# A change to a kernel

A Trainium2 kernel in raw Bass. Each change is traced through the code before it is run; then its result is given, and at the end why.

## The inputs

The reference program's inputs, by name, type and shape:

~~~text
x: float32 [2, 512, 128]
ctx_512: float32 [2, 77, 64]
L0_attn_Wqkv_w: float32 [128, 128]
L0_attn_Wqkv_b: float32 [128]
L0_attn_U: float32 [8, 32]
L0_attn_Wo_w: float32 [128, 128]
L0_xattn_Wq: float32 [128, 128]
L0_xattn_Wkv: float32 [256, 64]
L0_xattn_Wo: float32 [128, 128]
L0_ffn_w1: float32 [8, 352, 128]
L0_ffn_w2: float32 [8, 128, 352]
L0_ffn_w3: float32 [8, 352, 128]
L0_ffn_new_w1: float32 [1, 352, 128]
L0_ffn_new_w2: float32 [1, 128, 352]
L0_ffn_new_w3: float32 [1, 352, 128]
L0_ffn_gate_weight: float32 [8, 128]
L0_ffn_new_gate_weight: float32 [1, 128]
L0_ffn_gate_bias: float32 [1]
L1_attn_W_dt: float32 [128, 128]
L1_attn_b_dt: float32 [128]
L1_attn_W_B: float32 [16, 128]
L1_attn_W_C: float32 [16, 128]
L1_attn_D_param: float32 [128]
L1_attn_A_log: float32 [128, 16]
L1_attn_gamma: float32 [128]
L1_attn_beta: float32 [128]
L1_xattn_Wq: float32 [128, 128]
L1_xattn_bq: float32 [128]
L1_xattn_Wk: float32 [64, 128]
L1_xattn_bk: float32 [128]
L1_xattn_Wv: float32 [64, 128]
L1_xattn_bv: float32 [128]
L1_xattn_Wo: float32 [128, 128]
L1_xattn_bo: float32 [128]
L1_ffn_g1: float32 [128]
L1_ffn_g2: float32 [128]
L1_ffn_wq: float32 [128, 1024]
L1_ffn_wk: float32 [128, 256]
L1_ffn_wv: float32 [128, 256]
L1_ffn_wo: float32 [1024, 128]
L1_ffn_router_w: float32 [128, 8]
L1_ffn_router_b: float32 [8]
L1_ffn_w1: float32 [8, 128, 256]
L1_ffn_w2: float32 [8, 128, 256]
L1_ffn_w3: float32 [8, 256, 128]
L2_attn_WQ: float32 [128, 128]
L2_attn_bQ: float32 [128]
L2_attn_WK: float32 [128, 128]
L2_attn_bK: float32 [128]
L2_attn_WV: float32 [128, 128]
L2_attn_bV: float32 [128]
L2_attn_WO: float32 [128, 128]
L2_attn_bO: float32 [128]
L2_attn_WQr: float32 [8, 16]
L2_attn_WKr: float32 [8, 16]
L2_xattn_Wq: float32 [128, 1024]
L2_xattn_Wk: float32 [64, 1024]
L2_xattn_Wv: float32 [64, 1024]
L2_xattn_Wo: float32 [1024, 128]
L2_xattn_bo: float32 [128]
L2_ffn_router_weight: float32 [32, 128]
L2_ffn_router_bias: float32 [32]
L2_ffn_gate_w: float32 [32, 64, 128]
L2_ffn_up_w: float32 [32, 64, 128]
L2_ffn_down_w: float32 [32, 128, 64]
L2_ffn_shared_gate_w: float32 [128, 128]
L2_ffn_shared_up_w: float32 [128, 128]
L2_ffn_shared_down_w: float32 [128, 128]
L3_attn_proj: float32 [16, 8, 32]
L3_attn_w_qkv: float32 [384, 128]
L3_attn_w_out: float32 [128, 128]
L3_attn_b_out: float32 [128]
L3_attn_gamma: float32 [128]
L3_attn_beta: float32 [128]
L3_attn_w1: float32 [512, 128]
L3_attn_b1: float32 [512]
L3_attn_w2: float32 [128, 512]
L3_attn_b2: float32 [128]
L3_xattn_ln1_g: float32 [128]
L3_xattn_ln1_b: float32 [128]
L3_xattn_ln2_g: float32 [128]
L3_xattn_ln2_b: float32 [128]
L3_xattn_a1_wq: float32 [16, 128, 32]
L3_xattn_a1_wk: float32 [16, 128, 32]
L3_xattn_a1_wv: float32 [16, 128, 32]
L3_xattn_a1_li1_w: float32 [512, 128]
L3_xattn_a1_li1_b: float32 [128]
L3_xattn_a1_lnx_g: float32 [128]
L3_xattn_a1_lnx_b: float32 [128]
L3_xattn_a1_lny_g: float32 [128]
L3_xattn_a1_lny_b: float32 [128]
L3_xattn_a1_ln3_g: float32 [128]
L3_xattn_a1_ln3_b: float32 [128]
L3_xattn_a1_li2_w: float32 [128, 512]
L3_xattn_a1_li2_b: float32 [512]
L3_xattn_a1_li3_w: float32 [512, 128]
L3_xattn_a1_li3_b: float32 [128]
L3_xattn_a2_wq: float32 [16, 128, 32]
L3_xattn_a2_wk: float32 [16, 64, 32]
L3_xattn_a2_wv: float32 [16, 64, 32]
L3_xattn_a2_li1_w: float32 [512, 128]
L3_xattn_a2_li1_b: float32 [128]
L3_xattn_a2_lnx_g: float32 [128]
L3_xattn_a2_lnx_b: float32 [128]
L3_xattn_a2_lny_g: float32 [64]
L3_xattn_a2_lny_b: float32 [64]
L3_xattn_a2_ln3_g: float32 [128]
L3_xattn_a2_ln3_b: float32 [128]
L3_xattn_a2_li2_w: float32 [128, 512]
L3_xattn_a2_li2_b: float32 [512]
L3_xattn_a2_li3_w: float32 [512, 128]
L3_xattn_a2_li3_b: float32 [128]
L3_ffn_W_r: float32 [128, 128]
L3_ffn_W_k: float32 [128, 128]
L3_ffn_W_v: float32 [128, 128]
L3_ffn_mu_r: float32 [128]
L3_ffn_mu_k: float32 [128]
~~~

## The kernel

This version passes the check below. Parts that the changes do not touch are left out, as marked.

~~~python
import itertools
from collections import namedtuple
from contextlib import ExitStack
import numpy as np
import concourse.bass as bass
from concourse import mybir
from concourse.alu_op_type import AluOpType as ALU
ACT = mybir.ActivationFunctionType
F32 = mybir.dt.float32
BF16 = mybir.dt.bfloat16
U32 = mybir.dt.uint32
AX_X = mybir.AxisListType.X
P = 128
B, S = 2, 512
TOK = B * S
NT = TOK // P
ST = S // P
# ... lines 18 to 21 left out
ROUND = 1.5 * 2.0 ** 23
class Signal:
    def __init__(self, sem):
        self.sem, self.base, self.sent = sem, 0, 0
    def up(self, n=1):
        self.sent += n
        return self.sem
    def at(self, n):
        return self.base + n
def width(pack):
    return sum(cols for _, _, cols in MATRICES[pack])
# ... lines 33 to 41 left out
    def big2(self, a, n):
        return self.big[1][:, a:a + n]
# ... lines 44 to 51 left out
        at = 0
# ... lines 53 to 58 left out
        memory, at = self.memories[pack]
# ... lines 60 to 76 left out
    s.base = s.sent
    return s
def seq(eng, step, ins):
    ins.then_inc(step.up(), 1)
    eng.wait_ge(step.sem, step.sent)
# ... lines 82 to 128 left out
    dve_step = counter(c, "dve_step")
# ... lines 130 to 163 left out
def act_copy(c, dst, bias=None, scale=1.0, func=None):
# ... lines 165 to 167 left out
        return c.nc.scalar.activation(dst, bank, func or ACT.Identity, bias=0.0 if bias is None else bias, scale=scale)
    return emit
def dve_copy(c, dst, bias=None, row=None):
# ... lines 171 to 177 left out
def halves(c, products, rows, dst, bias=None, first="act"):
    other = "dve" if first == "act" else "act"
    out = []
    for half, who in ((0, first), (1, other)):
# ... lines 182 to 185 left out
Norm = namedtuple("Norm", "out eps rms second rows plain turned plain_turned", defaults=(1e-5, False, None, None, None, (), None))
Front = namedtuple("Front", "src dst bf make", defaults=(False, None))
def product_of(c, srcT, w, n=1):
    return lambda t: [(srcT[:, i, t * P:(t + 1) * P], w[:, i * P:(i + 1) * P]) for i in range(n)]
def turned_back(c, srcT):
    return product_of(c, srcT.unsqueeze(1), c.ident[:])
def copy_scaled(c, eng, dst, src, g, b):
    if g is None:
        return eng.tensor_copy(dst, src)
    if b is None:
        return eng.tensor_scalar(dst, src, g, None, ALU.mult)
    return eng.tensor_scalar(dst, src, g, b, ALU.mult, ALU.add)
class Norms:
    SUM, FRONT, TURNED = (2, 3), (4, 5), (0, 1, 6, 7)
    def __init__(self, c, product, steps, base=None, row=None, total=None, front=None, weigh=None, store=None, sums=None,
                 turned=None, fronts=None, by_halves=False):
        self.c, self.product, self.steps, self.front, self.weigh, self.store = c, product, steps, front, weigh, store
# ... lines 203 to 209 stand in the diff
        self.front_ready, self.front_act, self.front_dve, self.sum_ready, self.stats_ready, self.rstd_ready, self.shift_ready = (
            counter(c, name(x)) for x in ("front_ready", "front_act", "front_dve", "sum_ready", "stats_ready", "rstd_ready", "shift_ready"))
        self.norm_ready, self.turned_ready, self.plain_act, self.plain_dve, self.plain_turned = (counter(c, name(x)) for x in (
            "norm_ready", "turned_ready", "plain_act", "plain_dve", "plain_turned"))
        self.step = counter(c, name("norm_step"))
    def place(self, i, half):
        return half * len(self.steps) + i if self.by_halves else 2 * i + half
    def source(self, i, t):
# ... lines 218 to 241 stand in the diff
            heads_done(pe, 0)
        if self.front:
            self.turn_front(pe, 0)
            yield
            pe.wait_ge(self.front_dve.sem, self.front_dve.at(1))
        yield from self.add_up(pe, 0)
    def leave(self):
        self.FRONT, self.TURNED = (4, 6), (0, None, 6, None)
        if not self.front:
            self.SUM = (2, 5)
        return self
# ... lines 253 to 255 left out
    def product_second(self, pe):
        if self.front:
            pe.wait_ge(self.front_act.sem, self.front_act.at(1))
        yield from self.add_up(pe, 1)
    def leave_second(self, summed=False):
# ... lines 261 to 268 stand in the diff
        self.own_sum(dve, 0)
        for i, s in enumerate(self.steps):
            self.own_stats(dve, i, 0)
            if s is self.final and (self.front or self.by_halves):
# ... lines 273 to 279 stand in the diff
        for i in range(len(self.steps)):
            if i:
                self.own_stats(dve, i, 1)
# ... lines 283 to 289 stand in the diff
        if heads_done:
            heads_done(pe, 1)
        self.front_second(pe)
        for _ in self.product_second(pe):
            pass
        for pair in range(NT // 2 if final.turned else 0):
            self.turn_pair(pe, pair)
        for half in range(2 if final.plain_turned is not None else 0):
            done = self.plain_dve if half else self.plain_act
            pe.wait_ge(done.sem, done.at(1))
# ... lines 300 to 302 left out
    def turn_pair(self, pe, pair):
        c = self.c
        pe.wait_ge(self.norm_ready.sem, self.norm_ready.at(pair + 1))
        for k in range(2):
            last = c.nc.tensor.transpose(c.bank[self.TURNED[pair]][:, k * P:(k + 1) * P], self.final.out[:, 2 * pair + k, :], c.ident[:])
        last.then_inc(self.turned_ready.up(), 1)
    def move_pair(self, queue, eng, pair):
        c = self.c
        queue.wait_ge(self.turned_ready.sem, self.turned_ready.at(pair + 1))
        for dst, g, b in self.final.turned:
            d, src = dst[:, 2 * pair * P:2 * (pair + 1) * P], c.bank[self.TURNED[pair]][:, 0:2 * P]
            if eng is c.nc.vector:
                copy_scaled(c, eng, d, src, g, b)
            elif g is None:
# ... lines 317 to 331 stand in the diff
                last = scalar.copy(d, src)
            else:
                last = scalar.activation(d, src, ACT.Identity, bias=0.0 if b is None else b, scale=g)
        last.then_inc(self.moved.up(), 1)
# ... lines 336 to 356 left out
    def turn_plain(self, pe, half):
        c, done = self.c, self.plain_dve if half else self.plain_act
        pe.wait_ge(done.sem, done.at(1))
# ... lines 360 to 362 left out
    def move_plain(self, queue, copy, half):
        queue.wait_ge(self.plain_turned.sem, self.plain_turned.at(half + 1))
        copy(self.final.plain_turned[:, half * S:(half + 1) * S], self.c.bank[self.FRONT[half]][:, :])
    def scale(self, i, t):
# ... lines 367 to 381 stand in the diff
        for t in self.tiles(half):
            last = vector.bn_stats(c.stats[:, t, :], self.source(i, t))
        seq(dve, step, last)
        for t in self.tiles(half):
            last = vector.bn_aggr(mv[:, t, :], c.stats[:, t, :])
        seq(dve, step, last)
        var = mv[:, ts, 1]
        if s.rms:
            seq(dve, step, vector.tensor_tensor(mv[:, ts, 0], mv[:, ts, 0], mv[:, ts, 0], ALU.mult))
            seq(dve, step, vector.tensor_tensor(var, var, mv[:, ts, 0], ALU.add))
        if s.second is None:
            vector.tensor_scalar(var, var, s.eps, None, ALU.add).then_inc(self.stats_ready.up(), 1)
        else:
            vector.tensor_scalar(c.spread[:, half, 0, :], var, s.eps, None, ALU.add)
            vector.tensor_scalar(c.spread[:, half, 1, :], var, 1.0 + s.second, s.eps * s.second, ALU.mult, ALU.add).then_inc(
                self.stats_ready.up(), 1)
        if s.rows:
            for t in self.tiles(half):
                last = vector.scalar_tensor_tensor(out=s.out[:, t, :], in0=self.source(i, t), scalar=mv[:, t, 0:1], in1=s.rows[0],
                                                   op0=ALU.subtract, op1=ALU.mult)
            seq(dve, step, last)
    def own_norm(self, dve, i, half):
        c, s, step = self.c, self.steps[i], self.step
        vector, mv = c.nc.vector, c.mv
        dve.wait_ge(self.rstd_ready.sem, self.rstd_ready.at(self.place(i, half) + 1))
        if s.plain is not None and (half == 0 or s is not self.final):
            vector.scalar_tensor_tensor(out=c.shift[:, half, :], in0=mv[:, half * ST:(half + 1) * ST, 0], scalar=-1.0,
                                        in1=c.both[:, half, 0, :], op0=ALU.mult, op1=ALU.mult).then_inc(self.shift_ready.up(), 1)
        for t in self.tiles(half):
            if s.rows:
                b = s.rows[1] if len(s.rows[1].shape) == 2 else s.rows[1][:, t, :]
                last = vector.scalar_tensor_tensor(out=s.out[:, t, :], in0=s.out[:, t, :], scalar=self.scale(i, t), in1=b,
                                                   op0=ALU.mult, op1=ALU.add)
            elif s.rms:
                last = vector.tensor_scalar(s.out[:, t, :], self.source(i, t), self.scale(i, t), None, ALU.mult)
            else:
                last = vector.tensor_scalar(s.out[:, t, :], self.source(i, t), mv[:, t, 0:1], self.scale(i, t), ALU.subtract, ALU.mult)
            if s is self.final and t % 2:
# ... lines 420 to 429 stand in the diff
                    heads_done(dve, 0)
                self.front.make(dve, self.step, 0).then_inc(self.front_made.up(), 1)
            dve.wait_ge(self.front_ready.sem, self.front_ready.at(1))
            vector.tensor_copy(self.front.dst[:, 0:S], self.front_bank(0)[:, 0:S]).then_inc(self.front_dve.up(), 1)
    def dve_rest(self, dve, heads_done=None):
        c, final, n = self.c, self.final, len(self.steps)
        vector = c.nc.vector
        if self.front and self.front.make:
            if heads_done:
                heads_done(dve, 1)
            self.front.make(dve, self.step, 1).then_inc(self.front_made.up(), 1)
        for half in range(2):
# ... lines 442 to 458 left out
    def powers(self, pool):
        for i in range(len(self.steps)):
            for half in range(2):
                self.power(pool, i, half)
    def powers_of(self, pool, half):
        for i in range(len(self.steps)):
            self.power(pool, i, half)
    def power(self, pool, i, half):
        c, ts = self.c, slice(half * ST, (half + 1) * ST)
        pool.wait_ge(self.stats_ready.sem, self.stats_ready.at(self.place(i, half) + 1))
        if self.steps[i].second is None:
            power = c.nc.gpsimd.tensor_tensor(c.rstd[:, ts], c.mv[:, ts, 1], c.minus_half[:, 0:ST], ALU.pow)
        else:
            power = c.nc.gpsimd.tensor_tensor(c.both[:, half], c.spread[:, half], c.minus_half[:, 0:2 * ST].rearrange("p (z t) -> p z t", z=2),
                                              ALU.pow)
        power.then_inc(self.rstd_ready.up(), 1)
    def act_rest(self, act):
        c, final = self.c, self.final
# ... lines 477 to 487 left out
        for pair in range(3 if final.turned else 0):
# ... lines 489 to 518 left out
def row_attention(c, key_tiles, dk, queries, keys, vop, scale, Y, mask=None, projections=(), needs=None, finish=None, defer=False,
                  prior=None, early=0, late=0, ones=None, loads=(), dense=0, pace=1):
# ... lines 521 to 527 stand in the diff
    W = P // HB
    turned = dk == 8
    M = dk + 1 if turned else dk
    nkt, klen, pairs, NEP = len(key_tiles), sum(key_tiles), HB // 2, 4
    groups = [(b, k) for b in range(B) for k in range(HEADS // HB)]
    NG = len(groups)
    R = NG * nkt
    packed = ST * klen <= S
    units = [(j, tl) for tl in ([list(range(ST))] if packed else [[t] for t in range(ST)]) for j in range(HB)]
    U = len(units)
    per_round, NU = U // nkt, U * NG
    halved = HB == 2
    added_up = halved and nkt > 1
# ... lines 541 to 544 left out
    turn_after = 4 if added_up else 3
    later = turn_after + (2 if nkt > 1 else 1)
    RING = [c.bank[0], c.bank[1], c.bank[7]] if turned else [c.bank[0], c.bank[1]]
    NR = len(RING)
# ... lines 549 to 551 left out
    MX = c.MX[:, :, 0:HB]
    NM = c.NM.rearrange("p z t (j r) -> p z t j r", j=HB)
    (ring_ready, ring_free, negmax_ready, score_ready, exp_ready, value_ready, out_moved, inverse_ready, masked_ready, cleared, room_cleared,
     projected, project_free, dve_step, added, den_ready, den_moved, ones_ready) = (counter(c, n) for n in (
         "ring_ready", "ring_free", "negmax_ready", "score_ready", "exp_ready", "value_ready", "out_moved", "inverse_ready",
         "masked_ready", "cleared", "room_cleared", "projected", "project_free", "dve_step", "added", "den_ready", "den_moved", "ones_ready"))
    filled, emptied = itertools.count(), itertools.count()
# ... lines 559 to 568 left out
    def summed(r):
        return r // batch_rounds if 0 <= r < R and r % batch_rounds == batch_rounds - 1 else None
# ... lines 571 to 585 left out
        _, rows, cols = projections[n][:3]
        return c.bank[project_banks[n]][0:rows, 0:cols]
    def project(pe, n):
        products, _, _, _, after = projections[n]
# ... lines 590 to 654 left out
        pair = r * pairs + j // 2
# ... lines 656 to 715 left out
    def turn_sums(pe, s):
# ... lines 717 to 722 left out
        if n >= NR:
            pe.wait_ge(ring_free.sem, ring_free.at(n - NR + 1))
        for t in range(ST):
            last = nc.tensor.transpose(RING[n % NR][:, t * P:(t + 1) * P], OT[:, s % 2, t * P:(t + 1) * P], c.ident[:])
        last.then_inc(ring_ready.up(), 1)
    def spread_inverses(pe, g):
        n = spread[g] = next(filled)
        pe.wait_ge(inverse_ready.sem, inverse_ready.at(g // per_batch + 1))
        pe.wait_ge(ring_free.sem, ring_free.at(n - NR + 1))
        for t in range(ST):
            last = nc.tensor.transpose(RING[n % NR][:, t * P:(t + 1) * P], c.RW[:, g % 2, t, :], c.ident[:])
        last.then_inc(ring_ready.up(), 1)
    def heads_done(pe, b):
# ... lines 736 to 741 stand in the diff
        bank = RING[n % NR]
        dve.wait_ge(ring_ready.sem, ring_ready.at(n + 1))
# ... lines 744 to 746 left out
        if packed:
            src, dst = bank[:, 0:ST * klen].rearrange("p (t m) -> p t m", t=ST), MX[:, u // U % 2, j, :]
        else:
            src, dst = bank[:, 0:last_key(tl[0])], MX[:, u // U % 2, j, tl[0]:tl[0] + 1]
        nc.vector.tensor_reduce(dst, src, AX_X, ALU.max).then_inc(ring_free.up(), 1)
        return n
    def negmax(dve, g, n):
        dve.wait_ge(ring_free.sem, ring_free.at(n + 1))
        m = MX[:, g % 2].rearrange("p j t -> p t j")
        if turned:
            row = c.RW[:, g % 2].rearrange("p t (j w) -> p t j w", j=HB)[:, :, :, 8]
            if g == 0:
                dve.wait_ge(room_cleared.sem, room_cleared.at(1))
            nc.vector.tensor_scalar(row, m, -1.0, None, ALU.mult).then_inc(negmax_ready.up(), 1)
            return
        hi, lo = NM[:, g % 2, :, :, 0], NM[:, g % 2, :, :, 1]
        seq(dve, dve_step, nc.vector.scalar_tensor_tensor(out=hi, in0=m, scalar=-2.0, in1=m, op0=ALU.mult, op1=ALU.add))
        nc.vector.scalar_tensor_tensor(out=lo, in0=m, scalar=-1.0, in1=hi, op0=ALU.mult, op1=ALU.subtract).then_inc(negmax_ready.up(), 1)
# ... lines 765 to 807 left out
        last = nc.scalar.copy(place(g), OV[:, :])
# ... lines 809 to 816 left out
    with nc.Block() as block:
        @block.tensor
        def _(pe):
            for pack in loads:
                pe.wait_ge(c.loaded[pack], 16)
            if prior:
# ... lines 823 to 830 left out
                if not prior.begun:
                    prior.turn_half(pe, 0)
                    prior.await_moved(pe, 0)
# ... lines 834 to 849 left out
                first += 2
# ... lines 851 to 857 stand in the diff
                    scores(pe, r)
# ... lines 859 to 878 left out
                    masked_values(pe, r - 1)
# ... lines 880 to 886 stand in the diff
            if finish and not defer:
# ... lines 888 to 919 left out
        def _(dve):
# ... lines 921 to 932 left out
            if turned and prior:
                prior.await_moved(dve, 1)
                clear()
            move_negmax(dve, 0)
            for r in range(R + later):
# ... lines 938 to 950 left out
                    n = reduce_max(dve, u)
# ... lines 952 to 958 stand in the diff
        @block.gpsimd
        def _(pool):
# ... lines 961 to 964 left out
            if prior and not prior.begun:
# ... lines 966 to 972 stand in the diff
                    continue
                pool.wait_ge(exp_ready.sem, exp_ready.at(r + 1))
                if i == 1:
# ... lines 976 to 979 left out
                    nc.gpsimd.tensor_tensor(total[:, :, first:], whole[:, :, first:], w[:, :, first:], ALU.add).then_inc(added.up(), 1)
                else:
                    pool.wait_ge(added.sem, added.at(g * (nkt - 1) + i - 1))
                    nc.gpsimd.tensor_tensor(total[:, :, first:], total[:, :, first:], w[:, :, first:], ALU.add).then_inc(added.up(), 1)
# ... lines 984 to 989 stand in the diff
                nc.gpsimd.tensor_tensor(EM[pair % NEP], E[pair % NEP][:, :, i * P:(i + 1) * P], hidden, ALU.mult).then_inc(
                    masked_ready.up(), 1)
# ... lines 992 to 998 stand in the diff
    seq(dve, step, vector.tensor_scalar(amax[:, ts], amax[:, ts], 1e-6, None, ALU.max))
    seq(dve, step, vector.reciprocal(r7[:, ts], amax[:, ts]))
    for t in range(half * ST, (half + 1) * ST):
        last = vector.tensor_scalar(t1[:, t, :], src[:, t, :], r7[:, t:t + 1], 7.0, ALU.mult, ALU.mult)
# ... lines 1003 to 1009 stand in the diff
    proj, amax = c.Y8, c.amax
    room_ready, ident_ready, rows_ready, total_ready, sign_ready, sign_turned, sign_moved, heads_ready = (counter(c, n) for n in (
        "room_ready", "ident_ready", "tern_rows", "tern_total", "tern_sign", "tern_turned", "sign_moved", "heads_ready"))
    quantised, q_turned, q_moved, product_ready, projected, keys_rotated, keys_cut_act, keys_cut_dve, queries_rotated = (counter(c, n) for n in (
        "quantised", "q_turned", "q_moved", "product_ready", "values_made", "keys_rotated", "keys_cut_act", "keys_cut_dve", "queries_rotated"))
    turned_ready, act_freed, dve_freed = (counter(c, n) for n in ("turned_ready", "act_freed", "dve_freed"))
    step, pool_step = counter(c, "dve_step"), counter(c, "pool_step")
# ... lines 1017 to 1022 left out
    Q, K = heads_8(c, S)
    K = K.rearrange("p k t -> p (k t)")
# ... lines 1025 to 1038 left out
        t1, t2 = (view(p5[:, ts, :, :, k]) for k in range(2))
# ... lines 1040 to 1045 left out
    with nc.Block() as block:
# ... lines 1047 to 1104 left out
        def _(act):
# ... lines 1106 to 1118 left out
            for u in range(0, KU, 2):
                act.wait_ge(turned_ready.sem, turned_ready.at(u + 1))
                nc.scalar.copy(K[:, u * S:(u + 1) * S], c.bank[u][:, :]).then_inc(act_freed.up(), 1)
            act.wait_ge(turned_ready.sem, turned_ready.at(KU + 1))
# ... lines 1123 to 1126 left out
        def _(dve):
            dve.wait_ge(c.loaded["const"], 16)
            vector.tensor_copy(c.ident_bf[:], c.m("ident"))
# ... lines 1130 to 1133 left out
            for z in range(2):
# ... lines 1135 to 1141 stand in the diff
            seq(dve, step, vector.tensor_scalar(thr[:, 1, :], c.bank[0][:, 0:2], -0.05 / P, None, ALU.mult))
            for z in range(2):
                vector.tensor_scalar(above[:, z, :], w[:, z, :], thr[:, 0, z:z + 1], None, ALU.is_ge)
# ... lines 1145 to 1151 stand in the diff
            vector.tensor_scalar(c.minus_later[:], c.m("later"), -1.0, None, ALU.mult)
# ... lines 1153 to 1155 left out
            vector.tensor_copy(c.pick.rearrange("p j m -> p (j m)"), c.m("pick"))
# ... lines 1157 to 1192 left out
def tiles_of(c, w, src, dst, k, half, bias=None, after=None):
    d = dst[:, k, half * S:(half + 1) * S]
    return ([(w[:, k * P:(k + 1) * P], src[:, half * S:(half + 1) * S])], P, S, act_copy(c, d, bias=bias), after)
def context_tile(c, w, src, dst, k, bias=None):
    return ([(w[:, k * P:(k + 1) * P], src)], P, B * SK, act_copy(c, dst[:, k], bias=bias), None)
def natural(c, srcT, w, dst, width, row=None):
    n = srcT.shape[1]
    products = [(srcT, w)] + ([] if row is None else [(c.ones[0:1, 0:n], row[0:1])])
    return (products, n, w.shape[1], lambda act, bank: c.nc.scalar.copy(dst, bank.rearrange("p (h d) -> p h d", d=width)), None)
def heads_8(c, klen):
    Q = c.big1(0, 4 * TOK).rearrange("p (k t) -> p k t", k=4)
    K = c.big1(4 * TOK, 4 * B * klen).rearrange("p (k t) -> p k t", k=4)
    return Q, K
def attention_8(c, key_tiles, scale, chunked=False, **kwargs):
    single = len(key_tiles) == 1
    klen = sum(key_tiles)
    Q, K = heads_8(c, klen)
# ... lines 1210 to 1233 left out
def layer0_attention(c):
    nc = c.nc
    amax = c.amax
    Q, K = heads_8(c, S)
    projections = [tiles_of(c, c.headmat, c.q32[:, 0], Q, k, half) for half in range(2) for k in range(4)]
    def weigh(dve, step, half, psum):
        ts = slice(half * ST, (half + 1) * ST)
        for t in range(half * ST, (half + 1) * ST):
            last = nc.vector.scalar_tensor_tensor(out=c.total[:, t, :], in0=psum[:, t % ST * P:(t % ST + 1) * P],
                                                  scalar=amax[:, t:t + 1], in1=c.alpha[:, 1, :], op0=ALU.mult, op1=ALU.mult)
        seq(dve, step, last)
# ... lines 1245 to 1252 stand in the diff
        @block.gpsimd
        def _(pool):
            c.nc.gpsimd.memset(ap, value)
def cross_attention_8(c, wq, wk, wv, wo, bq, bk, bv, bo, norm, **kwargs):
    ctxT = c.m("ctxT")[0:CTX]
    Q, K = heads_8(c, SK)
# ... lines 1259 to 1264 left out
    return attention_8(c, [SK], 8.0 ** -0.5, projections=projections, needs=needs, ones=v[:, :, :, 8], early=6, late=10, dense=10,
                       finish=lambda: Norms(c, product_of(c, c.yT8, wo), [norm], c.X, row=bo, front=Front(c.Y8, c.yT8[:, 0])), **kwargs)
# ... lines 1267 to 1269 left out
    return Norms(c, turned_back(c, c.outT), [step], base, sums=(7, 2), turned=(7, None, 6, None), fronts=(7, 4))
def moe(c, srcT, router, E, parts, picks, fill, mix, outT, routing, prior, own, loads=(), context=None, pass_on=None, load=()):
# ... lines 1272 to 1278 left out
    N, LAG = len(steps), 10
# ... lines 1280 to 1284 left out
    G, U, CW, ACC = c.bank[0:2], c.bank[2:4], c.bank[4:6], c.bank[6]
# ... lines 1286 to 1294 left out
    with nc.Block() as block:
# ... lines 1296 to 1302 left out
        def _(pe):
            def up(s):
                half, k = steps[s]
                w1, w3, _, _ = parts[k]
                m = w1.shape[1]
                x = srcT[:, half * S:(half + 1) * S]
                if s >= 2:
                    pe.wait_ge(multiplied.sem, multiplied.at(s - 1))
                nc.tensor.matmul(G[s % 2][0:m, :], w1, x, start=True, stop=True).then_inc(gate_ready.up(), 1)
                nc.tensor.matmul(U[s % 2][0:m, :], w3, x, start=True, stop=True).then_inc(gate_ready.up(), 1)
# ... lines 1313 to 1318 left out
            def spread_weights(s):
# ... lines 1320 to 1326 left out
                nc.tensor.matmul(CW[i % 2][0:pick.shape[1], :], pick, c.cwT[:, half * S:(half + 1) * S], start=True, stop=True).then_inc(
# ... lines 1328 to 1342 left out
                last.then_inc(logits_ready.up(), 1)
# ... lines 1344 to 1367 stand in the diff
                if context and s >= BESIDE:
# ... lines 1369 to 1400 left out
        @block.scalar
# ... lines 1402 to 1408 stand in the diff
                for i in range(2):
# ... lines 1410 to 1441 left out
        def _(dve):
# ... lines 1443 to 1454 left out
            def weight(s):
# ... lines 1456 to 1458 left out
                    return
# ... lines 1460 to 1466 stand in the diff
            for s in range(N + LAG):
# ... lines 1468 to 1497 left out
                    own.move_plain(dve, nc.vector.tensor_copy, 1)
# ... lines 1499 to 1505 stand in the diff
# ... lines 1506 to 1511 left out
    ts = slice(tiles[0], tiles[-1] + 1)
# ... lines 1513 to 1522 left out
    ts = slice(tiles[0], tiles[-1] + 1)
    for t in tiles:
        last = nc.vector.max(c.top_v[:, t, :], values[:, t, 0:E])
# ... lines 1526 to 1528 left out
        last = nc.vector.max_index(c.top_i[:, t, :], c.top_v[:, t, :], values[:, t, 0:E])
# ... lines 1530 to 1535 left out
    nc, step = c.nc, counter(c, "dve_step")
# ... lines 1537 to 1540 left out
        ts = slice(tiles[0], tiles[-1] + 1)
# ... lines 1542 to 1547 left out
        mine, other, total, inverse = sel[:, ts], oh[:, ts], c.small8[:, 0, ts], c.small8[:, 1, ts]
# ... lines 1549 to 1569 left out
        first, last = a // L0HID, (a + m - 1) // L0HID
# ... lines 1571 to 1574 left out
        prior, experts_norm(c, Norm(c.XN, second=1e-5, plain=c.X, turned=[(c.xnT, c.col("L1_attn_gamma"), c.col("L1_attn_beta"))],
                                    plain_turned=c.XT), c.X), loads=["moe0"], load=["moe1", "turned"])
def layer1_scan(c):
    nc = c.nc
    vector, scalar = nc.vector, nc.scalar
    N = 16
# ... lines 1581 to 1586 left out
    pick = c.big3(0, N * P)[0:96].bitcast(BF16).rearrange("p (n m) -> p n m", n=2 * N)
    a, bx, h, ch = (c.big3(2048 + 1024 * i, TOK).rearrange("p (z t) -> p z t", z=2) for i in range(4))
    step, act_step = counter(c, "dve_step"), counter(c, "act_step")
    (dt_made, bc_made, weights_ready, diag_ready, pick_made, abs_ready, dt_read, neg_ready, soft_ready, bc_dve, bc_act, part_off, dt_ready, in_ready,
     driven, a_ready, decay_used, ch_ready, summed) = (counter(c, n) for n in (
         "dt_made", "bc_made", "weights_ready", "diag_ready", "pick_made", "abs_ready", "dt_read", "neg_ready", "soft_ready", "bc_dve", "bc_act",
         "part_off", "dt_ready", "in_ready", "driven", "a_ready", "decay_used", "ch_ready", "sum_done"))
# ... lines 1594 to 1743 left out
    product_ready, terms_ready, sum_ready = (counter(c, n) for n in ("product_ready", "terms_ready", "sum_ready"))
# ... lines 1745 to 1777 left out
    prior = row_attention(c, [P] * ST, 64, lambda b, k: y[:, k, b * S:(b + 1) * S], lambda b, k: K[:, k % 2, b * S:(b + 1) * S],
                  lambda b, h, i: V[:, b * ST + i, h % 4, 0:64], 0.125, y, mask="causal",
                  projections=[natural(c, nT[:, t * P:(t + 1) * P], c.m("wv"), V[:, t], 64) for t in range(NT)], defer=True,
                  finish=lambda: Norms(c, product_of(c, y, c.m("wo"), 8), [Norm(c.XN, eps=1e-6, rms=True, turned=[(hT, c.col("L1_ffn_g2"), None)])],
                                       c.X))
    E = L1E
    step = counter(c, "dve_step")
# ... lines 1785 to 1790 left out
        half, ts = tiles[0] // ST, slice(tiles[0], tiles[-1] + 1)
        v = lambda i: s_(i)[:, ts]
        first, second, room1, room2, mine = oh1[:, ts], oh2[:, ts], tmp1[:, ts], tmp2[:, ts], cum[:, ts]
        bank = c.bank[7][:, 0:NT * 32].rearrange("p (t e) -> p t e", t=NT)[:, ts, 0:E]
# ... lines 1795 to 1876 left out
        Routing(score, choose, count, added_base), prior, own, pass_on=PassOn(turn_own, add_own), load=["moe2", "l3"])
    return own
def layer2_attention(c, prior):
# ... lines 1880 to 1882 left out
    V = c.VH[:, 0:NT * HEADS * 9].rearrange("p (t h e) -> p t h e", t=NT, h=HEADS)
# ... lines 1884 to 1903 left out
def layer2_cross(c, prior):
    y = c.big1(0, 8 * TOK).rearrange("p (k t) -> p k t", k=8)
    V = c.VH[0:SK, 0:B * HEADS * 64].rearrange("p (b h e) -> p b h e", b=B, h=HEADS)
    ctxT = c.m("ctxT")[0:CTX]
    K = c.big3(4 * TOK, 8 * B * SK).rearrange("p (k t) -> p k t", k=8)
# ... lines 1909 to 1965 left out
def layer2_moe(c, prior):
    nc, step = c.nc, counter(c, "dve_step")
    E, NG, PG = L2E, 4, 8
# ... lines 1969 to 2035 left out
def feed_forward(c, prior, srcT, w1, b1, own, beside, ahead=None):
# ... lines 2037 to 2041 left out
    with nc.Block() as block:
        @block.tensor
        def _(pe):
            def up(half):
                for u in range(4 * half, 4 * half + 4):
                    if u >= 2:
                        pe.wait_ge(h_ready.sem, h_ready.at(u - 1))
                    k = units[u][1]
                    nc.tensor.matmul(banks[u % 2][:, :], w1[:, k * P:(k + 1) * P], srcT[:, half * S:(half + 1) * S], start=True, stop=True).then_inc(
                        up_ready.up(), 1)
            prior.front_second(pe)
# ... lines 2053 to 2062 stand in the diff
            for _ in own.add_up(pe, 0):
                pass
            prior.await_moved(pe, 1)
# ... lines 2066 to 2071 left out
        @block.scalar
# ... lines 2073 to 2079 stand in the diff
                    nc.scalar.activation(h[:, k, half * S:(half + 1) * S], banks[u % 2][:, :], ACT.Gelu, bias=b1[:, k:k + 1], scale=1.0).then_inc(
                        h_ready.up(), 1)
            for half in range(1 if own.begun else 2):
                own.plain_step(act, half)
# ... lines 2084 to 2090 stand in the diff
            beside(dve, step)
            own.first_half(dve)
            if not own.begun:
                for _ in own.second_half(dve):
# ... lines 2095 to 2101 stand in the diff
            for half in range(1 if own.begun else 2):
                own.powers_of(pool, half)
def layer3_attention(c, left):
# ... lines 2105 to 2108 left out
    V = c.VH[:, 0:NT * 4 * 33].rearrange("p (t h e) -> p t h e", t=NT, h=4)
# ... lines 2110 to 2113 left out
    w, proj, mask = c.m("L3_wqkvT"), c.m("L3_proj"), c.m("block_kv")
# ... lines 2115 to 2117 left out
    Z, IN, KV, NUM = [c.bank[i] for i in (0, 1, 7)], [c.bank[3], c.bank[5]], [c.bank[4], c.bank[6]], [c.bank[3], c.bank[5]]
# ... lines 2119 to 2358 left out
def layer3_ffn(c, left, out_dram):
# ... lines 2360 to 2363 left out
    K, R = [c.bank[0], c.bank[3]], [c.bank[1], c.bank[7]]
    def weigh(dve, step, half, bank):
        ts = slice(half * ST, (half + 1) * ST)
        dve.wait_ge(r_ready.sem, r_ready.at(half + 1))
        seq(dve, step, nc.vector.tensor_tensor(c.total[:, ts, :], bank.rearrange("p (t f) -> p t f", t=ST), r[:, ts, :], ALU.mult))
        return nc.vector.tensor_tensor(c.total[:, ts, :], c.total[:, ts, :], c.X[:, ts, :], ALU.add)
# ... lines 2370 to 2429 left out
def decoder(nc, dram, out_dram):
    with ExitStack() as ctx:
# ... lines 2432 to 2480 left out
        bf = lambda ap: ap.bitcast(BF16)
# ... lines 2482 to 2487 left out
        c.Y8f, c.Y8 = c.big2(3 * TOK, TOK), c.big2(3 * TOK, TOK).rearrange("p (t f) -> p t f", t=NT)
# ... lines 2489 to 2494 stand in the diff
        c.cwT = bf(c.big3(0, TOK // 2))[0:96]
# ... lines 2496 to 2506 left out
        psum = c.ps("banks", [P, 8 * 512])
# ... lines 2508 to 2512 left out
        def load(sp):
            sp.dma_start(c.X[:], x_in).then_inc(x_loaded, 16)
# ... lines 2515 to 2656 left out
~~~

## The check

Each version is built for the chip and then run in the instruction-level simulator with its race detector on. The run must end, and the outputs must be finite and agree with the reference within bounds. A version can fail by a data race, a semaphore race, a deadlock, NaN or inf, wrong values, a read of memory that it has not written, or a refusal by the build. The simulator fills memory that was never written with NaN and refuses most reads of bytes that still belong to an earlier tile. The race detector takes semaphore waits and drains, with what follows from them, as order. Queue order serves between TensorE's matmuls and transposes, except in the row-tile case below; on another engine it does not order a compute instruction's write after an earlier compute instruction's read, whatever the distance. It also counts as data races, when nothing orders them, two engines on one PSUM bank and 32-partition quadrant, reads included; two matmuls from different row tiles of one tiling mode into one bank and quadrant; and two Pool instructions in which different Q7 cores both read or both write the same 16 partitions, the cores being counted from each operand's start partition. A wait on an engine's compute instruction covers its earlier compute instructions. Most reads of SBUF or PSUM bytes last written under another tensor's name are refused, padding included.

## Change 1, to the kernel above

~~~diff
--- before.py
+++ after.py
@@ -203,7 +203,7 @@
         self.base, self.row, self.total = base, row, c.total if total is None else total
         self.final = steps[-1]
         self.SUM, self.TURNED, self.FRONT = sums or self.SUM, turned or self.TURNED, fronts or self.FRONT
-        self.by_halves, self.begun, self.summed = by_halves, False, False
+        self.by_halves, self.begun, self.summed, self.inside = by_halves, False, False, False
         c.norms_made += 1
         name = lambda x: f"{x}_{c.norms_made % 2}"
         self.front_made, self.moved = counter(c, name("front_made")), counter(c, name("turned_moved"))
@@ -218,24 +218,29 @@
         return (self.steps[i - 1].out if i else self.total)[:, t, :]
     def tiles(self, half):
         return range(half * ST, (half + 1) * ST)
+    def nth(self, half):
+        return half + 1 - self.inside
     def front_bank(self, half):
         return (self.c.banks_bf if self.front.bf else self.c.bank)[self.FRONT[half]]
-    def turn_front(self, pe, half):
+    def turn_front(self, pe, half, bank=None, done=None):
         c = self.c
         if self.front.make:
             pe.wait_ge(self.front_made.sem, self.front_made.at(half + 1))
+        if bank is None:
+            bank = self.front_bank(half)
         for k, t in enumerate(self.tiles(half)):
-            last = c.nc.tensor.transpose(self.front_bank(half)[:, k * P:(k + 1) * P], self.front.src[:, t, :],
-                                         c.ident_bf[:] if self.front.bf else c.ident[:])
-        last.then_inc(self.front_ready.up(), 1)
-    def add_up(self, pe, half):
+            last = c.nc.tensor.transpose(bank[:, k * P:(k + 1) * P], self.front.src[:, t, :], c.ident_bf[:] if self.front.bf else c.ident[:])
+        last.then_inc((done or self.front_ready).up(), 1)
+    def add_up(self, pe, half, bank=None, done=None):
         c = self.c
+        if bank is None:
+            bank = c.bank[self.SUM[half]]
         for k, t in enumerate(self.tiles(half)):
             products = self.product(t)
             for i, (lhsT, rhs) in enumerate(products):
-                last = c.nc.tensor.matmul(c.bank[self.SUM[half]][:, k * P:(k + 1) * P], lhsT, rhs, start=(i == 0), stop=(i == len(products) - 1))
+                last = c.nc.tensor.matmul(bank[:, k * P:(k + 1) * P], lhsT, rhs, start=(i == 0), stop=(i == len(products) - 1))
             if k == ST - 1:
-                last.then_inc(self.sum_ready.up(), 1)
+                last.then_inc((done or self.sum_ready).up(), 1)
             yield
     def pe_first(self, pe, heads_done=None):
         if heads_done:
@@ -261,8 +266,12 @@
         self.begun, self.summed = True, summed
         self.TURNED = (self.TURNED[0], None, 6, None)
         return self
+    def go_inside(self):
+        self.inside = self.begun = True
+        self.FRONT, self.SUM, self.TURNED = (None, 6), (None, 6), (None, None, 6, None)
+        return self
     def await_moved(self, eng, half):
-        eng.wait_ge(self.moved.sem, self.moved.at(half + 1))
+        eng.wait_ge(self.moved.sem, self.moved.at(self.nth(half)))
     def first_half(self, dve):
         if self.front and self.front.make:
             self.front.make(dve, self.step, 1).then_inc(self.front_made.up(), 1)
@@ -273,7 +282,9 @@
                 self.own_sum(dve, 1)
             self.own_norm(dve, i, 0)
     def second_half(self, dve):
-        if not self.front and not self.by_halves and not self.summed:
+        if self.inside and self.front and self.front.make:
+            self.front.make(dve, self.step, 1).then_inc(self.front_made.up(), 1)
+        if self.inside or not self.front and not self.by_halves and not self.summed:
             self.own_sum(dve, 1)
         self.own_stats(dve, 0, 1)
         yield
@@ -283,7 +294,7 @@
             self.own_norm(dve, i, 1)
     def move_front(self, act):
         if self.front:
-            act.wait_ge(self.front_ready.sem, self.front_ready.at(2))
+            act.wait_ge(self.front_ready.sem, self.front_ready.at(self.nth(1)))
             self.c.nc.scalar.copy(self.front.dst[:, S:2 * S], self.front_bank(1)[:, 0:S]).then_inc(self.front_act.up(), 1)
     def pe_rest(self, pe, heads_done=None):
         c, final = self.c, self.final
@@ -317,15 +328,20 @@
                 eng.copy(d, src)
             else:
                 eng.activation(d, src, ACT.Identity, bias=0.0 if b is None else b, scale=g)
-    def turn_half(self, pe, half):
+    def turn_half(self, pe, half, bank=None, done=None):
         c = self.c
         pe.wait_ge(self.norm_ready.sem, self.norm_ready.at(2 * half + 2))
+        if bank is None:
+            bank = c.bank[self.TURNED[2 * half]]
         for k, t in enumerate(self.tiles(half)):
-            last = c.nc.tensor.transpose(c.bank[self.TURNED[2 * half]][:, k * P:(k + 1) * P], self.final.out[:, t, :], c.ident[:])
-        last.then_inc(self.turned_ready.up(2), 2)
+            last = c.nc.tensor.transpose(bank[:, k * P:(k + 1) * P], self.final.out[:, t, :], c.ident[:])
+        if done:
+            last.then_inc(done.up(), 1)
+        else:
+            last.then_inc(self.turned_ready.up(2), 2)
     def move_half(self, act, half):
         scalar = self.c.nc.scalar
-        act.wait_ge(self.turned_ready.sem, self.turned_ready.at(2 * half + 2))
+        act.wait_ge(self.turned_ready.sem, self.turned_ready.at(2 * self.nth(half)))
         for dst, g, b in self.final.turned:
             d, src = dst[:, half * S:(half + 1) * S] if len(dst.shape) == 2 else dst[:, half, :], self.c.bank[self.TURNED[2 * half]][:, :]
             if g is None:
@@ -367,15 +383,17 @@
         if self.steps[i].second is not None:
             return self.c.both[:, t // ST, 1, t % ST:t % ST + 1]
         return self.c.rstd[:, t:t + 1]
-    def own_sum(self, dve, half):
+    def own_sum(self, dve, half, bank=None, done=None):
         vector, ts = self.c.nc.vector, slice(half * ST, (half + 1) * ST)
-        dve.wait_ge(self.sum_ready.sem, self.sum_ready.at(half + 1))
+        if bank is None:
+            dve.wait_ge(self.sum_ready.sem, self.sum_ready.at(self.nth(half)))
+            bank = self.c.bank[self.SUM[half]]
         if self.weigh:
-            seq(dve, self.step, self.weigh(dve, self.step, half, self.c.bank[self.SUM[half]]))
+            seq(dve, done or self.step, self.weigh(dve, self.step, half, bank))
             return
         base = self.base if self.row is None else self.total
-        psum = self.c.bank[self.SUM[half]].rearrange("p (t f) -> p t f", t=ST)
-        seq(dve, self.step, vector.tensor_tensor(self.total[:, ts, :], psum, base[:, ts, :], ALU.add))
+        psum = bank.rearrange("p (t f) -> p t f", t=ST)
+        seq(dve, done or self.step, vector.tensor_tensor(self.total[:, ts, :], psum, base[:, ts, :], ALU.add))
     def own_stats(self, dve, i, half):
         c, s, ts, step = self.c, self.steps[i], slice(half * ST, (half + 1) * ST), self.step
         vector, mv = c.nc.vector, c.mv
@@ -420,10 +438,13 @@
                 last.then_inc(self.norm_ready.up(), 1)
         if s is not self.final:
             seq(dve, step, last)
+    def take_row(self, dve):
+        if self.row is not None:
+            seq(dve, self.step, self.c.nc.vector.tensor_tensor(self.total[:], self.base[:], self.row.unsqueeze(1).broadcast_to([P, NT, P]),
+                                                               ALU.add))
     def dve_first(self, dve, heads_done=None):
         vector = self.c.nc.vector
-        if self.row is not None:
-            seq(dve, self.step, vector.tensor_tensor(self.total[:], self.base[:], self.row.unsqueeze(1).broadcast_to([P, NT, P]), ALU.add))
+        self.take_row(dve)
         if self.front:
             if self.front.make:
                 if heads_done:
@@ -521,7 +542,7 @@
     nc = c.nc
     finish = finish and finish()
     if defer:
-        finish.leave()
+        finish.leave().go_inside()
     if not prior:
         early = late = 0
     HB = 2 if dk == 64 else 4
@@ -736,6 +757,57 @@
         g = (b + 1) * NG // B - 1
         item = sums_turned[g] if turned else spread[g]
         pe.wait_ge(ring_free.sem, ring_free.at(item + 1))
+    first_written = NG // B * nkt - 1 + (turn_after if turned else later)
+    at_front = first_written + 1
+    at_sum = at_front + (1 if finish and finish.front else 0)
+    at_norm = at_sum + (2 if nkt > 1 else 1)
+    at_turn = at_norm + 1
+    norm_item = {}
+    def fill_item(pe, kind):
+        n = next(filled)
+        norm_item[kind] = n
+        if n >= NR:
+            pe.wait_ge(ring_free.sem, ring_free.at(n - NR + 1))
+        return RING[n % NR]
+    def first_half_filled(pe, r):
+        if r == at_front and finish.front:
+            if not finish.front.make:
+                heads_done(pe, 0)
+            bank = fill_item(pe, "front")
+            finish.turn_front(pe, 0, bank[:, 0:S // 2].bitcast(BF16) if finish.front.bf else bank, ring_ready)
+        if r == at_sum:
+            if finish.front:
+                pe.wait_ge(ring_free.sem, ring_free.at(norm_item["front"] + 1))
+            else:
+                heads_done(pe, 0)
+            for _ in finish.add_up(pe, 0, fill_item(pe, "sum"), ring_ready):
+                pass
+        if r == at_turn:
+            finish.turn_half(pe, 0, fill_item(pe, "turned"), ring_ready)
+    def empty_item(dve):
+        n = next(emptied)
+        dve.wait_ge(ring_ready.sem, ring_ready.at(n + 1))
+        return RING[n % NR]
+    def first_half_emptied(dve, r):
+        if r == first_written:
+            finish.take_row(dve)
+            if finish.front and finish.front.make:
+                heads_done(dve, 0)
+                finish.front.make(dve, finish.step, 0).then_inc(finish.front_made.up(), 1)
+        if r == at_front and finish.front:
+            bank = empty_item(dve)
+            src = bank[:, 0:S // 2].bitcast(BF16) if finish.front.bf else bank
+            nc.vector.tensor_copy(finish.front.dst[:, 0:S], src[:, 0:S]).then_inc(ring_free.up(), 1)
+        if r == at_sum:
+            finish.own_sum(dve, 0, empty_item(dve), ring_free)
+            finish.own_stats(dve, 0, 0)
+        if r == at_norm:
+            finish.own_norm(dve, 0, 0)
+        if r == at_turn:
+            bank = empty_item(dve)
+            for dst, g, b in finish.final.turned:
+                last = copy_scaled(c, nc.vector, dst[:, 0:S], bank[:, :], g, b)
+            last.then_inc(ring_free.up(), 1)
     def reduce_max(dve, u):
         j, tl = units[u % U]
         n = next(emptied)
@@ -851,7 +923,7 @@
             turn_negmax(pe, 0)
             if projections:
                 pe.wait_ge(project_free.sem, project_free.at(len(projections)))
-            product = finish.pe_first(pe, heads_done) if finish else iter(())
+            product = finish.pe_first(pe, heads_done) if finish and not defer else iter(())
             for r in range(R + later):
                 soon, rest = ahead(r)
                 if r < R:
@@ -880,7 +952,9 @@
                 if not turned and summed(r - later) is not None:
                     for x in range(per_batch):
                         spread_inverses(pe, summed(r - later) * per_batch + x)
-                if r == R or r == R + 1 and added_up or r > R and summed(r - turn_after) is not None:
+                if defer:
+                    first_half_filled(pe, r)
+                elif r == R or r == R + 1 and added_up or r > R and summed(r - turn_after) is not None:
                     next(product, None)
             for _ in product:
                 pass
@@ -952,7 +1026,9 @@
                 if not turned and summed(r - later) is not None:
                     for x in range(per_batch):
                         normalise(dve, summed(r - later) * per_batch + x)
-                if finish and r == R:
+                if defer:
+                    first_half_emptied(dve, r)
+                elif finish and r == R:
                     finish.dve_first(dve, heads_done)
             if finish and not defer:
                 finish.dve_rest(dve, heads_done)
@@ -966,7 +1042,11 @@
                 prior.powers_of(pool, 0)
             if prior:
                 prior.powers_of(pool, 1)
+            if defer and not added_up and mask != "future":
+                finish.power(pool, 0, 0)
             for r in range(R if added_up else 0):
+                if defer and r == at_sum + 1:
+                    finish.power(pool, 0, 0)
                 g, i = r // nkt, r % nkt
                 w, first, total = E[r % NEP], start(i), c.added
                 if i == 0:
@@ -984,6 +1064,8 @@
             hidden = c.key_later[:].unsqueeze(1).broadcast_to([P, 2, P])
             for pair in range(R * pairs if mask == "future" else 0):
                 i = tile(pair // pairs)
+                if defer and pair == (at_sum + 1) * pairs:
+                    finish.power(pool, 0, 0)
                 pool.wait_ge(exp_ready.sem, exp_ready.at(pair + 1))
                 if pair >= NEP:
                     pool.wait_ge(value_ready.sem, value_ready.at((pair - NEP) // pairs + 1))
@@ -992,7 +1074,7 @@
             if finish and not defer:
                 finish.powers(pool)
     return finish if defer else None
-def quantised_half(c, dve, step, src, half):
+def quantised_half(c, dve, step, src, half, dst):
     vector, ts = c.nc.vector, slice(half * ST, (half + 1) * ST)
     t1, r7, amax = c.total, c.rstd, c.amax
     seq(dve, step, vector.tensor_reduce(amax[:, ts], src[:, ts, :], AX_X, ALU.max, apply_absolute_value=True))
@@ -1003,7 +1085,7 @@
     vector.tensor_scalar(amax[:, ts], amax[:, ts], 1.0 / 7.0, None, ALU.mult)
     seq(dve, step, last)
     seq(dve, step, vector.tensor_scalar(t1[:, ts, :], t1[:, ts, :], ROUND, ROUND - 8.0, ALU.add, ALU.max))
-    return vector.tensor_scalar(c.q_bf[:, ts, :], t1[:, ts, :], ROUND, 7.0, ALU.subtract, ALU.min)
+    return vector.tensor_scalar(dst[:, ts, :], t1[:, ts, :], ROUND, 7.0, ALU.subtract, ALU.min)
 def begin(c, x_loaded, vectors_loaded, load):
     nc = c.nc
     vector = nc.vector
@@ -1135,7 +1217,7 @@
                 last = vector.tensor_scalar(diag[:, z, :], c.ident[:], rows[:, z:z + 1], None, ALU.mult)
             last.then_inc(rows_ready.up(), 1)
             dve.wait_ge(x_loaded, 16)
-            quantised_half(c, dve, step, c.X, 0).then_inc(quantised.up(), 1)
+            quantised_half(c, dve, step, c.X, 0, c.q_bf).then_inc(quantised.up(), 1)
             dve.wait_ge(total_ready.sem, total_ready.at(1))
             vector.tensor_copy(c.alpha.rearrange("p z m -> p (z m)"), c.bank[1][:, 0:2 * P])
             vector.tensor_scalar(thr[:, 0, :], c.bank[0][:, 0:2], 0.05 / P, None, ALU.mult)
@@ -1145,7 +1227,7 @@
                 last = vector.tensor_scalar(below[:, z, :], w[:, z, :], thr[:, 1, z:z + 1], None, ALU.is_le)
             seq(dve, step, last)
             vector.tensor_tensor(above, above, below, ALU.subtract).then_inc(sign_ready.up(), 1)
-            quantised_half(c, dve, step, c.X, 1).then_inc(quantised.up(), 1)
+            quantised_half(c, dve, step, c.X, 1, c.q_bf).then_inc(quantised.up(), 1)
             dve.wait_ge(sign_turned.sem, sign_turned.at(1))
             vector.tensor_copy(c.signT.rearrange("p z m -> p (z m)"), signs[:, 0:2 * P]).then_inc(sign_moved.up(), 1)
             vector.tensor_copy(c.key_later[:], c.m("later"))
@@ -1245,8 +1327,8 @@
         return nc.vector.tensor_tensor(c.total[:, ts, :], c.total[:, ts, :], c.X[:, ts, :], ALU.add)
     return attention_8(c, [P] * ST, 8.0 ** -0.5, chunked=True, projections=projections, defer=True, dense=2,
                 needs={(b, k): b * 4 + k + 1 for b in range(B) for k in range(4)},
-                finish=lambda: Norms(c, product_of(c, c.qT_bf[:].unsqueeze(1), c.signT[:, 1, :]), [Norm(c.X, turned=[(c.XT, None, None)])],
-                                     front=Front(c.q_bf, c.qT_bf, True, lambda dve, step, half: quantised_half(c, dve, step, c.Y8, half)),
+                finish=lambda: Norms(c, product_of(c, c.yqT_bf[:].unsqueeze(1), c.signT[:, 1, :]), [Norm(c.X, turned=[(c.XT, None, None)])],
+                                     front=Front(c.yq_bf, c.yqT_bf, True, lambda dve, step, half: quantised_half(c, dve, step, c.Y8, half, c.yq_bf)),
                                      weigh=weigh))
 def fill(c, ap, value):
     with c.nc.Block() as block:
@@ -1344,24 +1426,16 @@
             for pack in loads:
                 pe.wait_ge(c.loaded[pack], 16)
             prior.front_second(pe)
-            product = prior.product_second(pe)
-            if prior.front:
-                for _ in product:
-                    pass
-                for _ in range(5):
-                    nc.tensor.matmul(c.bank[5][:, :], c.ident_bf[:], c.pick.rearrange("p j m -> p (j m)"), start=True, stop=True)
-            else:
-                for _ in range(ST - 1):
-                    next(product)
-            prior.turn_half(pe, 0)
-            for _ in product:
-                pass
             for s in range(N + LAG + 1):
+                if s == 1:
+                    for _ in prior.product_second(pe):
+                        pass
                 if s == 6:
                     prior.turn_half(pe, 1)
                 for i in range(2):
                     if s == ROUTE[i]:
-                        prior.await_moved(pe, i)
+                        if i:
+                            prior.await_moved(pe, 1)
                         logits(i)
                 if s < N:
                     up(s)
@@ -1402,7 +1476,6 @@
         def _(act):
             prior.move_front(act)
             fill().then_inc(pick_ready.up(), 1)
-            prior.move_half(act, 0)
             for s in range(N + LAG + 1):
                 if s == 6:
                     prior.move_half(act, 1)
@@ -1460,7 +1533,6 @@
                 dve.wait_ge(raw_ready.sem, raw_ready.at(s + 1))
                 dve.wait_ge(cw_made.sem, cw_made.at(cw_no[s] + 1))
                 nc.vector.tensor_tensor(hid[0:m, s % NB, :], hid[0:m, s % NB, :], CW[cw_no[s] % 2][0:m, :], ALU.mult).then_inc(weighted.up(), 1)
-            prior.first_half(dve)
             norm = prior.second_half(dve)
             choices = [routing.choose(dve, parts_cleared, range(i * ST, (i + 1) * ST)) for i in range(2)]
             chosen = None
@@ -1499,7 +1571,7 @@
         @block.gpsimd
         def _(pool):
             nc.gpsimd.memset(c.cw_parts[:], 0.0).then_inc(parts_cleared.up(), 1)
-            prior.powers(pool)
+            prior.powers_of(pool, 1)
             pool.wait_ge(prior.norm_ready.sem, prior.norm_ready.at(4))
             routing.besides(pool)
             own.power(pool, 0, 0)
@@ -2053,10 +2125,12 @@
             product = prior.product_second(pe)
             for _ in range(ST if prior.front else ST - 1):
                 next(product)
-            prior.turn_half(pe, 0)
+            if not prior.begun:
+                prior.turn_half(pe, 0)
             for _ in product:
                 pass
-            prior.await_moved(pe, 0)
+            if not prior.begun:
+                prior.await_moved(pe, 0)
             up(0)
             prior.turn_half(pe, 1)
             pe.wait_ge(h_ready.sem, h_ready.at(4))
@@ -2073,7 +2147,8 @@
         def _(act):
             prior.move_front(act)
             for half in range(2):
-                prior.move_half(act, half)
+                if half or not prior.begun:
+                    prior.move_half(act, half)
                 for u in range(4 * half, 4 * half + 4):
                     k = units[u][1]
                     act.wait_ge(up_ready.sem, up_ready.at(u + 1))
@@ -2084,7 +2159,8 @@
                 own.move_half(act, half)
         @block.vector
         def _(dve):
-            prior.first_half(dve)
+            if not prior.begun:
+                prior.first_half(dve)
             for _ in prior.second_half(dve):
                 pass
             dve.wait_ge(prior.norm_ready.sem, prior.norm_ready.at(4))
@@ -2095,7 +2171,7 @@
                     pass
         @block.gpsimd
         def _(pool):
-            for half in range(2):
+            for half in range(1 if prior.begun else 0, 2):
                 prior.powers_of(pool, half)
             if ahead:
                 ahead(pool)
@@ -2489,6 +2565,7 @@
         c.nT = c.big2(2 * TOK, TOK)
         c.q32 = c.big2(2 * TOK, TOK).rearrange("p (k t) -> p k t", k=1)
         c.yT8 = c.big1(0, TOK).rearrange("p (k t) -> p k t", k=1)
+        c.yq_bf, c.yqT_bf = bf(c.big2(2 * TOK, TOK // 2)).rearrange("p (t f) -> p t f", t=NT), bf(c.big2(5 * TOK // 2, TOK // 2))
         c.q_bf, c.qT_bf = bf(c.big1(6 * TOK, TOK // 2)).rearrange("p (t f) -> p t f", t=NT), bf(c.big1(7 * TOK, TOK // 2))
         c.moe_sg = c.big1(0, TOK).rearrange("p (z t) -> p z t", z=2)
         c.outT, c.xnT = c.big2(TOK, TOK), c.big2(0, TOK)
~~~

### Trace

1. Hunks in order.
- Norms init: new flag `inside`.
- `nth`: new count helper; `turn_front`, `add_up`: optional bank and semaphore.
- `go_inside`: FRONT, SUM and TURNED of half 1 all become bank 6. `await_moved` counts with `nth`.
- `second_half`: makes front half 1 and adds sum 1 when `inside`. `move_front`, `turn_half`, `move_half`, `own_sum`: same parameters or counts.
- `take_row`: split from `dve_first`.
- `row_attention`: deferred norms run half 0 through RING on PE and DVE; Pool gets `finish.power(pool, 0, 0)`.
- `quantised_half`: destination argument; layer 0 uses `yq_bf`, `yqT_bf`.
- `moe` and `feed_forward`: half 0 of `prior` removed; moe's sum 1 moves to s == 1.
- decoder: `yq_bf`, `yqT_bf` in big2.

2. Counts of the new rounds. Layer 0 has dk 8, HB 4 and 4 groups per batch (the `needs` dictionary has k in 0..3), so NG = 8, nkt = 4, R = 32. `turned` and not `added_up` give turn_after 3 and later 5. `first_written` = 4·4−1+3 = 18, `at_front` 19, `at_sum` 20, `at_norm` 22, `at_turn` 23, all inside range(37). Layer 1 has dk 64 and HB 2. With 8 groups per batch, R = 64, later 6, first_written 37, at_sum 38 (no front), at_norm 40, at_turn 41. Every round occurs once.

3. Can ring numbers of PE and DVE drift apart? PE takes `next(filled)` at the end of rounds 19, 20, 23; DVE takes `next(emptied)` at the end of the same rounds, both after the `spread_inverses`/`normalise` slot. Each new item gives one `ring_ready` and one `ring_free`: `turn_front(..., ring_ready)` against `tensor_copy ... ring_free.up()`, `add_up` (only at `k == ST - 1`) against `own_sum(..., ring_free)`, `turn_half` with `done.up(), 1` against the last `copy_scaled`. One for one, so the numbering stays aligned.

4. Does `seq(dve, done or self.step, ...)` wait for a reachable value? `step.sent` is taken after `up()`, and the printed `ring_free` increments come from DVE in program order, so the wait is for that very instruction. In the weighed path the PSUM read comes first under `self.step`; the returned add carries `ring_free`. PE therefore cannot refill the bank before the read is over.

5. First-half chain, layer 0, by hand. DVE r=18: `heads_done(dve, 0)`, then make half 0, front_made 1. PE r=19: `heads_done(pe, 0)` is skipped since `make` is set; `turn_front` waits front_made 1. DVE r=19 copies to `yqT_bf`. PE r=20 waits that item's `ring_free`, then sums. DVE r=20 weighs and takes stats; Pool, waiting since the block began, raises rstd_ready to 1. DVE r=22 normalises two pairs, norm_ready 2. PE r=23 waits `at(2)`, and DVE r=23 writes XT. Each wait points to an earlier round or to the same round's earlier side; no cycle appears here.

6. `quantised_half` ends by reading `c.total`, and `weigh` writes it on the same engine; that read-to-write pair needs more than queue order. Between them DVE waits in `empty_item` on a PE transpose that itself waited for `front_made`. That chain orders the pair.

7. Pool in layer 1: the power sits before round 39's add (`r == at_sum + 1`). It waits stats from DVE r=38; PE r=38 has adds up to round 38 available. DVE r=40 then gets rstd. Layer 0 takes the unconditional branch provided its mask is not "future"; none is passed in the printed call.

8. New storage. `q_bf` in big1 6·TOK..8·TOK overlaps layer 0's K (`big1(4 * TOK, 4 * B * klen)`), still read for batch 1, so the move to big2 2·TOK..3·TOK is needed. That range is `q32`, source of the projections. PE waits `project_free.at(len(projections))` before its loop, so every projection matmul is done long before DVE r=18, which waited on ring items filled later. `Y8` begins at 3·TOK, so the two halves of 2·TOK..3·TOK end exactly below it. First reads: `yq_bf` half 0 is written by DVE under `front_made`, `yqT_bf` half 0 under `ring_free`.

9. Is the bf16 view of a ring bank legal? `bank[:, 0:S // 2].bitcast(BF16)` is 256 words, that is 512 bf16, four transposes of 128 with unit step and aligned pairs. The Trainium skill's PSUM page says such transposes land each element at its own address. The new fp32 sums start each column group with `start=True` and finish it before the next, so clearing the bank's bits harms no open group.

10. `copy_scaled` on DVE replaces `move_half(act, 0)`: one PSUM tensor and a `[P, 1]` scalar, which is legal. `dst[:, 0:S]` presumes a 2-D destination; moe slices `srcT[:, half * S:(half + 1) * S]`, which agrees.

11. Half-1 counters. `front_made`: 1 from attention, 2 from `second_half`; `turn_front(pe, 1)` wants 2. `front_ready` gets its only increment now, and `nth(1)` = 1. `sum_ready` wants 1. `turned_ready` gets 2, `move_half` wants 2·1. `moved` wants 1. `norm_ready` reaches 4 and rstd place 1 wants 2. All agree.

12. Bank 6 carries front, sum, turned and then ACC in moe. Front to sum: `product_second` waits `front_act.at(1)`. Sum to turned: `turn_half` waits norm_ready 4, after DVE's sum read. Turned to ACC: `await_moved(pe, 1)` at ROUTE[1]; ACC's first step is not printed, but TURNED already named bank 6 for half 1.

13. Removed waits in moe: turn, move and await for half 0, first_half, power 0. XT half 0 is complete when the attention block ends, so `up(0)` needs none of them.

14. Could moe's DVE reach the front too late? PE calls `front_second` before `up(0)` and, if the prior's front has `make`, needs front_made 2, now made at the first `next(norm)`. If DVE performed the multiplication of step 0 first, it would wait for `up(0)` and with such a front the two would lock. The lines placing `next(norm)` are left out. If it precedes that multiplication, own_sum waits for PE's s == 1, after `up(0)` and before `up(2)` needs `multiplied`; that closes without a cycle. The printed lines do not decide it.

15. `feed_forward`: DVE runs all of `second_half` at once; `product_second` is drained before `up(0)`, `turn_half(1)` follows. Pool starts at half 1 if `prior.begun`. The order closes.

16. Weighing: printed handoffs match count for count. The riskiest new access is the write of `yq_bf` over `q32`, closed by the `project_free` wait. The remaining danger is a deadlock at moe's first `next(norm)`, possible but resting on unseen lines. The forecast is a pass.

Verdict before the run: it passes the check (chance of passing: 60 in 100).

### Result

The version passed the check. It also gave the right result on a Trainium2 chip.

## Why change 1 passed

A near version failed with a data race:

~~~text
RaceCondition: Single-core race (core 0)
READ(big2) without proper synchronization with prior op WRITE(big2) which is DVE instruction #186, but this READ is only synchronized with DVE instructions through #185.
Prior Instruction I-1551 : DVE TensorTensor wait:S[dve_step]>=22 out=[dt.float32@big2_set+3168:[[4096, 128], [128, 4], [1, 32]]] in=[dt.float32@banks_set:[[4096, 128], [32, 16], [1, 8]], dt.float32@reciprocals_set+16:[[32, 128], [1, 16], [0, 8]]] op=AluOpType.mult  update:S[ring_free]++1
[cut]
~~~

From that version to this one:

~~~diff
--- before.py
+++ after.py
@@ -793,4 +793,5 @@
             finish.take_row(dve)
             if finish.front and finish.front.make:
+                heads_done(dve, 0)
                 finish.front.make(dve, finish.step, 0).then_inc(finish.front_made.up(), 1)
         if r == at_front and finish.front:
~~~

The tightest place is the DVE's read of `c.Y8` at r = 18 in layer 0. In `first_half_emptied`, `finish.front.make` runs `quantised_half(c, dve, step, c.Y8, half, c.yq_bf)`, whose first instruction reduces four tiles of `c.Y8`. The same engine has just written the last heads there. `heads_done(dve, 0)` stands in front: g = (0 + 1)·8 // 2 − 1 = 3, item `sums_turned[3]`, then a wait for `ring_free.at(item + 1)`.

The near version lacks only that call. Its message names the unsynchronised write: a DVE TensorTensor at `big2_set+3168`, four tiles of 32 columns, with `update:S[ring_free]++1`. Since `Y8` begins at 3·1024 = 3072, offset 96 is group 3, and the update is on the semaphore `heads_done` waits for. The read is synchronised only through #185, one short of #186. The reader is not named; likely it is the `tensor_reduce`.

The deciding rule is that a VectorE read after a VectorE write needs a wait that covers the write's completion, or an explicit drain. The message applies it, and the Trainium skill's VectorE page states that the DRAIN does not make such a pair safe. Before the change, `dve_first` held the same call before `make`. Half 1 is made in the later block.

The trace in hindsight. Step 5 quotes the deciding call, "`heads_done(dve, 0)`, then make half 0", but never says that it orders the read of `Y8` after the last head's write. Step 6 treats only `c.total`, and step 16 names the `yq_bf` write over `q32` as riskiest; the near run shows a different one.

Step 8, "`q_bf` in big1 6·TOK..8·TOK", is false: `q_bf` fills 6·TOK to 6.5·TOK and `qT_bf` 7·TOK to 7.5·TOK. Both still lie in K's 4·TOK to 8·TOK.

Step 14 rested on left-out lines; the pass settles its deadlock doubt for this build. Step 12 left ACC's first use open; the simulator pass settles that too. Step 7 left the `mask == "future"` Pool branch untraced. Step 1 says that half 0 of `prior` is removed in `feed_forward`; the diff only guards it there, by `prior.begun`.

To carry over. When a change moves work that reads a buffer to an earlier point on the VectorE queue that wrote it, find the completion wait for the last write, even between two instructions of that engine.
